# A change to a kernel

A Trainium2 kernel in raw Bass. Each change is traced through the code before it is run; then its result is given, and at the end why.

## The inputs

From the reference program:

~~~python
kernel_name = 'mk_lm_tower_d1_tok_ids1024_r4_21d450'
~~~

The reference program's inputs, by name, type and shape:

~~~text
x: int32 [32, 256]
L0_tok_codebook: float32 [2048, 256]
L0_tok_W1: float32 [256, 1024]
L0_tok_b1: float32 [1024]
L0_tok_W2: float32 [1024, 256]
L0_tok_b2: float32 [256]
L0_attn_q_w: float32 [1024, 256]
L0_attn_k_w: float32 [256, 256]
L0_attn_v_w: float32 [256, 256]
L0_attn_o_w: float32 [256, 1024]
L0_attn_dw_r: float32 [256, 1, 7]
L0_attn_pw_r: float32 [256, 256]
L0_attn_dw_i: float32 [256, 1, 7]
L0_attn_pw_i: float32 [256, 256]
L0_attn_gate_w: float32 [256, 256]
L0_attn_alpha_raw: float32 [1]
L0_ffn_gate_weight: float32 [64, 256]
L0_ffn_e_bias: float32 [64]
L0_ffn_w1: float32 [64, 128, 256]
L0_ffn_w2: float32 [64, 256, 128]
L0_ffn_w3: float32 [64, 128, 256]
L0_ffn_shared_gate: float32 [256, 256]
L0_ffn_shared_up: float32 [256, 256]
L0_ffn_shared_down: float32 [256, 256]
~~~

## The kernel

This version passes the check below. Parts that the changes do not touch are left out, as marked.

~~~python
from contextlib import ExitStack
import numpy as np
import concourse.bass as bass
from concourse import mybir
F32 = mybir.dt.float32
F16 = mybir.dt.float16
I32 = mybir.dt.int32
ALU = mybir.AluOpType
ACT = mybir.ActivationFunctionType
AX = mybir.AxisListType.X
P = 128
B, N, D = 32, 256, 256
T = B * N
TILES = T // P
DH = D // P
CODES, HID = 2048, 1024
HC = HID // P
CHUNK = 64
BINS = CHUNK // 2 + 1
LOW = 4
HIGH = BINS - LOW
TAPS = 7
PAD = TAPS - 1
LOWC = 2 * 2 * LOW
SPEC = LOWC + 2 * 2 * HIGH
NH, NKV, HD = 16, 4, 64
GROUPS = TILES // 8
E, TOPK, NG, TG, FF, CAP = 64, 8, 8, 4, 128, 256
HALVES = CAP // P
XW = D + E
SCALE = 2.5
NEG = -1.0e30
COUNT_MAX = 512.0
TRASH = T
CREDIT = 2
def finished(eng, sem, step):
    eng.wait_ge(sem, step + (1 + CREDIT))
def pool_finished(pool, k, sem, step):
    finished(pool, sem, step)
    pool.sem_inc(k.pool_waited, 1)
class Kept:
    pass
class Chain:
    def __init__(self, eng, sem):
        self.eng, self.sem, self.n = eng, sem, 0
    def mark(self, ins):
        ins.then_inc(self.sem, 1)
        self.n += 1
        return self.n
    def reach(self, n):
        self.eng.wait_ge(self.sem, n)
    def link(self, ins):
        self.reach(self.mark(ins))
    def restart(self):
        self.reach(self.n)
        self.eng.sem_clear(self.sem)
        self.n = 0
# ... lines 58 to 93 left out
    before = (np.arange(NG)[None, :] < np.arange(NG)[:, None]).astype(float)
# ... lines 95 to 104 left out
def build(nc, d, out, sizes):
    ctx = ExitStack()
    with ctx:
        def sb(name, shape, dt=F32):
            return ctx.enter_context(nc.sbuf_tensor(name, shape, dt))
        def sem(name):
            return ctx.enter_context(nc.semaphore(name))
        k = Kept()
        k.dve_chain, k.act_chain, k.pool_chain = sem("dve_chain"), sem("act_chain"), sem("pool_chain")
        k.table = nc.dram_tensor("code_table", [CODES, 2 * D], F32)
        k.token_rows = nc.dram_tensor("token_rows", [T, XW], F32)
# ... lines 116 to 120 left out
        def part(n):
            at[0] += n
            return k.const[:, at[0] - n:at[0]]
# ... lines 124 to 146 left out
class Stage:
    def __init__(self, nc, tag):
        self.nc, self.tag, self.ctx = nc, tag, ExitStack()
    def __enter__(self):
        return self
    def __exit__(self, *a):
        return self.ctx.__exit__(*a)
    def sb(self, name, shape, dt=F32):
        return self.ctx.enter_context(self.nc.sbuf_tensor(f"{self.tag}_{name}", shape, dt))
    def bank(self, name, dt=F32):
        return self.ctx.enter_context(self.nc.psum_tensor(f"{self.tag}_ps_{name}", [P, 512], dt))
    def banks(self, name, n):
        return self.ctx.enter_context(self.nc.psum_tensor(f"{self.tag}_ps_{name}", [P, n, 512], F32))
    def sems(self, names):
        return [self.ctx.enter_context(self.nc.semaphore(f"{self.tag}_{n}")) for n in names.split()]
    def block(self):
        return self.ctx.enter_context(self.nc.Block())
def stage_a(nc, d, k):
    with Stage(nc, "a") as st:
# ... lines 166 to 173 left out
        def zpart(n):
            used[0] += n
            return k.z[:, used[0] - n:used[0]]
# ... lines 177 to 232 left out
        def _(act):
            act.wait_ge(w_loaded, 16 * 4)
            with act.Fori(0, 4) as g:
                for h in range(HC):
                    finished(act, up_done, g * HC + h)
                    if h == 0:
                        finished(act, down_done, g * 4 - 1)
                    nc.scalar.activation(hid[:, h, :], up[h % 2][:, :], ACT.Gelu_apprx_tanh,
                                         bias=b1[:, h:h + 1]).then_inc(gelu_done, 1)
            act.wait_ge(c_loaded, 16 * 5)
            nc.scalar.activation(k.alpha[:, 0:1], k.alpha_raw[:, :], ACT.Sigmoid)
        @block.gpsimd
        def _(pool):
            pool.wait_ge(c_loaded, 16 * 5)
            with pool.Fori(0, 8) as i:
                for par in range(2):
                    pool_finished(pool, k, var_ready, 2 * i + par)
                    nc.gpsimd.tensor_tensor(rstd[par], veps[par], k.cols[:, 4:5], ALU.pow).then_inc(rstd_ready, 1)
        @block.vector
        def _(dve):
            ch = Chain(dve, k.dve_chain)
            dve.wait_ge(w_loaded, 16 * 4)
            with dve.Fori(0, 4) as g:
                for r in range(4):
                    m, row = g * 4 + r, rows[r % 2]
                    finished(dve, down_done, m)
                    dve.wait_ge(row_stored[r % 2], g * 32 + 16 * (r // 2 + 1))
                    nc.vector.tensor_tensor(row[:, D:2 * D], down[r % 2][:, 0:D], b2, ALU.add).then_inc(row_read, 1)
                    finished(dve, row_read, m)
                    ch.link(nc.vector.bn_stats(stats, row[:, D:2 * D]))
                    ch.link(nc.vector.bn_aggr(mv[r % 2], stats))
                    nc.vector.tensor_scalar(veps[r % 2], mv[r % 2][:, 1:2], 1e-5, None, ALU.add).then_inc(var_ready, 1)
                    finished(dve, rstd_ready, m)
                    ch.link(nc.vector.tensor_scalar(row[:, 0:D], row[:, D:2 * D], mv[r % 2][:, 0:1], rstd[r % 2],
                                                    ALU.subtract, ALU.mult))
                    nc.vector.tensor_tensor(row[:, D:2 * D], row[:, 0:D], row[:, D:2 * D], ALU.add).then_inc(row_ready, 1)
                ch.restart()
def stage_b(nc, d, k):
    with Stage(nc, "b") as st:
# ... lines 272 to 294 left out
        BATCHES, PAIRS = B, B // 2
        @block.sync
        def _(sp):
            for s in stages:
                sp.sem_inc(s, CREDIT)
            sp.dma_start(pw[:, :, :, :], d["pw_T"].rearrange("r (c p) n -> p r c n", p=P)).then_inc(w_loaded, 16)
            sp.dma_start(gate_w[:, :, :], d["gate_wT"].rearrange("(c p) n -> p c n", p=P)).then_inc(w_loaded, 16)
            sp.dma_start(dw[:, :, :, :], d["dw"].rearrange("p (r c t) -> p r c t", r=2, c=DH)).then_inc(w_loaded, 16)
        @block.gpsimd
        def _(pool):
            def gather(s, slot):
                nc.gpsimd.tensor_copy(tile_idx[slot][:, :], k.idx[:, bass.ds(s * 2, 2)]).then_inc(idx_ready, 1)
                pool.wait_ge(idx_ready, s + 1)
                pool.sem_inc(k.pool_waited, 1)
                for t in range(2):
                    nc.gpsimd.indirect_dma_start(rows[slot][:, t, :], None, k.table[:, :],
                                                 bass.IndirectOffsetOnAxis(ap=tile_idx[slot][:, t:t + 1], axis=0),
                                                 bounds_check=CODES - 1).then_inc(rows_gathered[slot], 16)
            def keep(s, slot, rounds):
                pool.wait_ge(rows_gathered[slot], rounds)
                pool.sem_inc(k.pool_waited, 1)
                nc.gpsimd.tensor_copy(k.z[:, bass.ds(s * 2 * D, 2 * D)].rearrange("p (t n) -> p t n", t=2),
                                      rows[slot][:, :, D:2 * D]).then_inc(kept, 1)
                pool_finished(pool, k, kept, s)
                pool_finished(pool, k, dft_done, s)
            def z_add(s, slot):
                pool_finished(pool, k, summed, s)
                nc.gpsimd.tensor_tensor(k.z[:, bass.ds(s * 2 * D, 2 * D)], k.z[:, bass.ds(s * 2 * D, 2 * D)],
                                        total[slot % 2][:, :], ALU.add).then_inc(z_done, 1)
            def step(i, c, more=True):
                s = 4 * i + c
                slot = (c + 2) % 4
                if more or c + 2 < 8:
                    keep(s + 2, slot, i * 32 + 32 * ((c + 2) // 4 + 1))
                if more or c + 6 < 8:
                    gather(s + 6, slot)
                z_add(s, c % 4)
# ... lines 332 to 343 left out
        def _(pe):
            def spectrum(i, c):
                s, slot = 4 * i + c, c % 4
                pe.wait_ge(rows_gathered[slot], i * 32 + 32 * (c // 4 + 1))
                finished(pe, high_copied, s - 1)
                for c in range(DH):
                    for t in range(2):
                        x = rows[slot][:, t, c * P:(c + 1) * P]
                        nc.tensor.matmul(spec_ps[:, c, t * LOWC:(t + 1) * LOWC], x, k.dft[:, 0:LOWC], start=True, stop=True)
                        to = spec_ps[:, c, 2 * LOWC:2 * SPEC].rearrange("p (r t n) -> p r t n", r=2, t=2)[:, :, t, :]
                        mm = nc.tensor.matmul(to, x, k.dft[:, LOWC:SPEC].rearrange("p (r n) -> p r n", r=2),
                                              start=True, stop=True)
                mm.then_inc(dft_done, 1)
            def gate_up(s):
                finished(pe, low_copied, s)
                finished(pe, gate_ready, s - 1)
                for o in range(DH):
                    for c in range(DH):
                        mean = k.low_T[:, c, bass.ds(s * 2 * LOWC, 2 * LOWC)].rearrange("p (q n) -> p q n", n=2 * LOW)[:, :, 0]
                        mm = nc.tensor.matmul(gate_ps[:, o * 4:(o + 1) * 4], gate_w[:, c, o * P:(o + 1) * P], mean,
                                              start=c == 0, stop=c == DH - 1)
                mm.then_inc(gate_mm, 1)
            def gate_turn(s, par):
                finished(pe, gate_ready, s)
                finished(pe, gate_copied, s - 1)
                for t in range(2):
                    for o in range(DH):
                        q = (o * 2 + t) * 2
                        mm = nc.tensor.transpose(turn_ps[:, t * D + o * P:t * D + (o + 1) * P],
                                                 spread[par][:, q:q + 2, :].rearrange("p a n -> p (a n)"), k.ident)
                mm.then_inc(gate_turned, 1)
            def mixing(s, u, pair, pair_par):
                if u == 0:
                    finished(pe, gelu_done, pair)
                finished(pe, mixed_copied, s - 2)
                for r in range(2):
                    for c in range(DH):
                        mm = nc.tensor.matmul(mix_ps[0:4 * HIGH, u, r * D:(r + 1) * D], act_in[pair_par][:, c, r, u, :],
                                              pw[:, r, c, :], start=c == 0, stop=c == DH - 1)
                mm.then_inc(mixed, 1)
            def inverse(s, u):
                finished(pe, mixed_copied, s)
                finished(pe, summed, s - 2)
                for t in range(2):
                    for r in range(2):
                        mm = nc.tensor.matmul(back_ps[:, u, t * D:(t + 1) * D], k.idft_high[:, r, t, :], mix[u][:, r, :],
                                              start=r == 0, stop=r == 1)
                mm.then_inc(back_mm, 1)
            def body(i, j, last=PAIRS):
                pair, s = 2 * i + j, 4 * i + 2 * j
                if last > 2:
                    spectrum(i, 2 * j + 4)
                mixing(s, 0, pair, j % 2)
                if last > 1:
                    gate_up(s + 2)
                if last > 2:
                    spectrum(i, 2 * j + 5)
                mixing(s + 1, 1, pair, j % 2)
                if last > 1:
                    gate_turn(s + 2, 0)
                inverse(s, 0)
                if last > 1:
                    gate_up(s + 3)
                inverse(s + 1, 1)
                if last > 1:
                    gate_turn(s + 3, 1)
# ... lines 410 to 422 left out
        def _(act):
            def unpack(s, u, pair, pair_par):
                finished(act, dft_done, s)
                nc.scalar.activation(k.low_T[:, :, bass.ds(s * 2 * LOWC, 2 * LOWC)], spec_ps[:, :, 0:2 * LOWC],
                                     ACT.Copy).then_inc(low_copied, 1)
                finished(act, conv_done, pair - 2)
                for c in range(DH):
                    ins = nc.scalar.activation(high[pair_par][:, c, :, u, :, PAD:],
                                               spec_ps[:, c, 2 * LOWC:2 * SPEC].rearrange("p (r q l) -> p r q l", r=2, l=HIGH),
                                               ACT.Copy)
                ins.then_inc(high_copied, 1)
            def tap0(s, pair, pair_par):
                finished(act, high_copied, s)
                finished(act, gelu_done, pair - 2)
                for c in range(DH):
                    for r in range(2):
                        last = nc.scalar.activation(conv[pair_par][:, c, r, :, :],
                                                    high[pair_par][:, c, r, :, :, 0:HIGH].rearrange("p u q l -> p (u q) l"),
                                                    ACT.Copy, scale=dw[:, r, c, 0:1])
                last.then_inc(first_tap, 1)
            def gate_fn(s, u):
                finished(act, gate_mm, s)
                finished(act, gate_turned, s - 2)
                nc.scalar.activation(spread[u][:, :, :], gate_ps[:, 0:DH * 4].unsqueeze(2).to_broadcast([P, DH * 4, CHUNK]),
                                     ACT.Tanh, scale=0.5 / CHUNK).then_inc(gate_ready, 1)
            def gate_copy(s, slot, first=False):
                finished(act, gate_turned, s)
                if not first:
                    finished(act, summed, s - 4)
                nc.scalar.activation(gate[slot][:, :], turn_ps[:, :], ACT.Copy).then_inc(gate_copied, 1)
            def gelu(pair, pair_par, first=False):
                finished(act, conv_done, pair)
                if not first:
                    finished(act, mixed, pair * 2 - 3)
                nc.scalar.activation(act_in[pair_par][:, :, :, :, :].rearrange("p c r u n -> p (c r u n)"),
                                     conv[pair_par][:, :, :, :, :].rearrange("p c r q l -> p (c r q l)"), ACT.Gelu
                                     ).then_inc(gelu_done, 1)
            def mix_copy(s, u):
                finished(act, mixed, s)
                finished(act, back_mm, s - 2)
                nc.scalar.activation(mix[u][:, :, :].rearrange("p r n -> p (r n)"), mix_ps[0:4 * HIGH, u, :],
                                     ACT.Copy).then_inc(mixed_copied, 1)
            def body(i, j, last=PAIRS):
                pair, s, nxt = 2 * i + j, 4 * i + 2 * j, (2 * j + 2) % 4
                if last > 2:
                    unpack(s + 4, 0, pair + 2, j % 2)
                mix_copy(s, 0)
                if last > 2:
                    unpack(s + 5, 1, pair + 2, j % 2)
                if last > 1:
                    gate_fn(s + 2, 0)
                mix_copy(s + 1, 1)
                if last > 2:
                    tap0(s + 5, pair + 2, j % 2)
                if last > 1:
                    gate_copy(s + 2, nxt)
                    gate_fn(s + 3, 1)
                    gate_copy(s + 3, nxt + 1)
                    gelu(pair + 1, (j + 1) % 2)
# ... lines 482 to 498 left out
        def _(dve):
# ... lines 500 to 516 left out
            def sum_up(s, slot):
                finished(dve, back_mm, s)
                finished(dve, gate_copied, s)
                finished(dve, z_done, s - 2)
                nc.vector.scalar_tensor_tensor(out=total[slot % 2][:, :], in0=gate[slot][:, :], scalar=1.0,
                                               in1=back_ps[:, slot % 2, :], op0=ALU.add, op1=ALU.mult).then_inc(summed, 1)
            def body(i, j, last=PAIRS):
                pair, s = 2 * i + j, 4 * i + 2 * j
                if last > 1:
                    convolve(pair + 1, (j + 1) % 2)
                for u in range(2):
                    sum_up(s + u, (2 * j + u) % 4)
# ... lines 529 to 539 left out
            for j in range(2):
                body(rounds, j, last=2 - j)
            ch.restart()
def stage_c(nc, d, k):
    with Stage(nc, "c") as st:
# ... lines 545 to 567 left out
        INV = 1.0 / float(np.sqrt(HD))
        @block.sync
        def _(sp):
            for s in stages:
                sp.sem_inc(s, CREDIT)
            for w, name in ((q_w, "q_T"), (k_w, "k_T"), (v_w, "v_T"), (o_w, "o_T")):
                sp.dma_start(w[:, :, :], d[name].rearrange("(c p) n -> p c n", p=P)).then_inc(w_loaded, 16)
        @block.gpsimd
        def _(pool):
            with pool.Fori(0, GROUPS) as g:
                pool_finished(pool, k, kv_mm, g - 1)
                nc.gpsimd.tensor_copy(rows[:, :, :], k.low_T[:, :, bass.ds(g * P, P)]).then_inc(rows_ready, 1)
# ... lines 580 to 662 left out
        def _(dve):
            ch = Chain(dve, k.dve_chain)
            with dve.Fori(0, GROUPS) as g:
# ... lines 666 to 668 left out
                for n in range(4):
                    finished(dve, scores_mm, g * 4 + n)
                    finished(dve, turned, g * 4 + (n - 4) if n == 3 else g * 4 - 1)
                    ch.link(nc.vector.tensor_tensor(prob[:, n, :, :], psB[:, n, :].rearrange("p (i n) -> p i n", i=4),
                                                    k.mask.unsqueeze(1).to_broadcast([P, 4, P]), ALU.add))
                    ch.link(nc.vector.tensor_reduce(top[:, n, :], prob[:, n, :, :], AX, ALU.max))
                    nc.vector.tensor_scalar(shift[:, n, :], top[:, n, :], -INV, None, ALU.mult).then_inc(max_ready, 1)
                for n in range(4):
                    finished(dve, exp_done, g * 4 + n)
                    ch.link(nc.vector.reciprocal(rinv[:, n, :], rsum[:, n, :]))
                    nc.vector.tensor_tensor(prob[:, n, :, :], prob[:, n, :, :],
                                            rinv[:, n, :].unsqueeze(2).to_broadcast([P, 4, P]), ALU.mult
                                            ).then_inc(normed, 1)
                for n in range(2, 4):
# ... lines 683 to 694 left out
def stage_d(nc, d, k, out):
    QT = 4
    STEPS = TILES // QT
    QE = QT * E
    with Stage(nc, "d") as st:
# ... lines 700 to 720 left out
        biased = st.sb("biased", [P, QE])
        m1, n1 = st.sb("m1", [P, QT * NG * 4]), st.sb("n1", [P, QT * NG * 4])
        m2, n2, l2 = (st.sb(n, [P, QT * NG * 2]) for n in ("m2", "n2", "l2"))
        m3, n3, l3 = (st.sb(n, [P, QT * NG]) for n in ("m3", "n3", "l3"))
        ge, gt = st.sb("ge", [P, QT, NG * NG]), st.sb("gt", [P, QT, NG * NG])
        best = st.sb("best", [P, QT, 8])
        taken = st.sb("taken", [P, QE])
        sel = st.sb("sel", [P, QE], F16)
        sel_sum = st.sb("sel_sum", [P, E])
        before = st.sb("before", [P, E], F16)
# ... lines 731 to 761 left out
        def _(pool):
            pool.wait_ge(k.trash_zeroed, 1)
            pool.dma_start(out[T:T + CAP, :].rearrange("(t p) n -> p t n", p=P),
                           k.zeros.rearrange("p (t n) -> p t n", t=HALVES)).then_inc(k.trash_stored, 16)
            with pool.Fori(0, STEPS) as s:
                pool_finished(pool, k, var_ready, s)
                pool_finished(pool, k, x_ready, s - 1)
                nc.gpsimd.tensor_tensor(rstd[:, :], veps[:, :], k.cols[:, 4:5].to_broadcast([P, QT]), ALU.pow
                                        ).then_inc(pow_done, 1)
                pool_finished(pool, k, pow_done, s)
                nc.gpsimd.tensor_tensor(shift[:, :], neg_mean[:, :], rstd[:, :], ALU.mult).then_inc(rstd_ready, 1)
            pool.wait_ge(k.trash_stored, 16)
        @block.tensor
        def _(pe):
            def low_bins(i, c):
                s = 2 * i + c
                finished(pe, h_ready, s - 1)
                for t in range(QT):
                    mm = nc.tensor.matmul(low_ps[:, t // 2, t % 2 * D:(t % 2 + 1) * D], k.idft_low[:, QT * (c % 2) + t, :],
                                          k.att[:, bass.ds((i + c // 2) * D, D)], start=True, stop=True)
                mm.then_inc(low_mm, 1)
            def turn(s, par):
                finished(pe, x_ready, s)
                finished(pe, out_ready, s - 2)
                for t in range(QT):
                    for c in range(DH):
                        mm = nc.tensor.transpose(x_ps[:, c, t * P:(t + 1) * P], x[par][:, t, c * P:(c + 1) * P], k.ident)
                mm.then_inc(turned, 1)
            def routing(s, par):
                finished(pe, xT_ready, s)
                finished(pe, scores_ready, s - 1)
                for t in range(QT):
                    for c in range(DH):
                        mm = nc.tensor.matmul(route_ps[:, t * E:(t + 1) * E], xT[par][:, c, t * P:(t + 1) * P], route[:, c, :],
                                              start=c == 0, stop=c == DH - 1)
                mm.then_inc(route_mm, 1)
            def up(s, par, f):
                finished(pe, hidden_ready, s * 2 + (f - 1))
                for ps, o in ((gate_ps, 0), (up_ps, D)):
                    for c in range(DH):
                        mm = nc.tensor.matmul(ps[:, :], shared[:, c, o + f * P:o + (f + 1) * P], xT[par][:, c, :],
                                              start=c == 0, stop=c == DH - 1)
                mm.then_inc(up_mm, 1)
            def down_product(s):
                finished(pe, hidden_ready, s * 2 + 1)
                for t in range(QT):
                    for f in range(2):
                        mm = nc.tensor.matmul(x_ps[:, t // 2, t % 2 * D:(t % 2 + 1) * D], hidden[f][:, t * P:(t + 1) * P],
                                              down[:, f, :], start=f == 0, stop=f == 1)
                mm.then_inc(down_mm, 1)
            def count(s):
                finished(pe, chosen, s)
                finished(pe, total_ready, s - 1)
                finished(pe, counted, s - 1)
                for t in range(QT):
                    to = count_ps[:, t * E:(t + 1) * E]
                    nc.tensor.matmul(to, k.ones, before[:, :], start=True, stop=False)
                    for u in range(t):
                        nc.tensor.matmul(to, k.ones, sel[:, u * E:(u + 1) * E], start=False, stop=False)
                    mm = nc.tensor.matmul(to, k.tri, sel[:, t * E:(t + 1) * E], start=False, stop=True)
                mm.then_inc(counts_mm, 1)
            def body(i, par, last=STEPS):
                s, nxt = 2 * i + par, 1 - par
                up(s, par, 1)
                if last > 1:
                    turn(s + 1, nxt)
                    routing(s + 1, nxt)
                count(s)
                down_product(s)
                if last > 1:
                    up(s + 1, nxt, 0)
                if last > 2:
                    low_bins(i, par + 2)
            pe.wait_ge(w_loaded, 16 * 4)
            pe.wait_ge(counts_zeroed, 2)
            low_bins(0, 0)
            turn(0, 0)
            low_bins(0, 1)
            routing(0, 0)
            up(0, 0, 0)
            rounds = STEPS // 2 - 1
            with pe.Fori(0, rounds) as i:
                for par in range(2):
                    body(i, par)
            for par in range(2):
                body(rounds, par, last=2 - par)
        @block.scalar
        def _(act):
            def normalise(i, c):
                s, par = 2 * i + c, c % 2
                finished(act, rstd_ready, s)
                act.wait_ge(rows_stored[par], 16 * i + 16 * (c // 2 + 1))
                for t in range(QT):
                    ins = nc.scalar.activation(x[par][:, t, 0:D], h[par][:, t, :], ACT.Identity, scale=rstd[:, t:t + 1],
                                               bias=shift[:, t:t + 1])
                ins.then_inc(x_ready, 1)
            def turn_copy(s, par):
                finished(act, turned, s)
                finished(act, up_mm, 2 * s - 3)
                nc.scalar.activation(xT[par][:, :, :].rearrange("p c n -> p (c n)"),
                                     x_ps[:, :, :].rearrange("p c n -> p (c n)"), ACT.Copy).then_inc(xT_ready, 1)
            def score(s, par, first=False):
                finished(act, route_mm, s)
                finished(act, rows_ready, s - 2)
                nc.scalar.activation(scores[par][:, :], route_ps[:, 0:QE], ACT.Sigmoid).then_inc(scores_ready, 1)
            def silu_fn(s, f):
                finished(act, up_mm, s * 2 + f)
                finished(act, hidden_ready, s * 2 + (f - 2))
                nc.scalar.activation(silu[f][:, :], gate_ps[:, :], ACT.Silu).then_inc(silu_done, 1)
            def body(i, par, more=True):
                s, nxt = 2 * i + par, 1 - par
                silu_fn(s, 1)
                if more:
                    normalise(i, par + 1)
                    turn_copy(s + 1, nxt)
                    score(s + 1, nxt)
                    silu_fn(s + 1, 0)
            normalise(0, 0)
            finished(act, turned, 0)
            nc.scalar.activation(xT[0][:, :, :].rearrange("p c n -> p (c n)"),
                                 x_ps[:, :, :].rearrange("p c n -> p (c n)"), ACT.Copy).then_inc(xT_ready, 1)
            score(0, 0)
            silu_fn(0, 0)
            rounds = STEPS // 2 - 1
            with act.Fori(0, rounds) as i:
                for par in range(2):
                    body(i, par)
            for par in range(2):
                body(rounds, par, more=par == 0)
        @block.vector
        def _(dve):
            ch = Chain(dve, k.dve_chain)
            def tt(o, a, b, op):
                return nc.vector.tensor_tensor(o, a, b, op)
            def token_norm(s, par):
                finished(dve, low_mm, s)
                finished(dve, rstd_ready, s - 1)
                finished(dve, out_ready, s - 2)
                for b in range(2):
                    ch.mark(tt(h[par][:, 2 * b:2 * b + 2, :].rearrange("p t n -> p (t n)"), low_ps[:, b, :],
                               k.z[:, bass.ds(s * QT * D + b * 2 * D, 2 * D)], ALU.add))
                ch.reach(ch.n)
                for t in range(QT):
                    ch.mark(nc.vector.bn_stats(stats[:, t, :], h[par][:, t, :]))
                ch.reach(ch.n)
                for t in range(QT):
                    ch.mark(nc.vector.bn_aggr(mv[:, t, :], stats[:, t, :]))
                ch.reach(ch.n)
                nc.vector.tensor_scalar(neg_mean[:, :], mv[:, :, 0], -1.0, None, ALU.mult).then_inc(h_ready, 1)
                nc.vector.tensor_scalar(veps[:, :], mv[:, :, 1], 1e-5, None, ALU.add).then_inc(var_ready, 1)
            def choose(s, par):
                finished(dve, scores_ready, s)
                ch.link(tt(biased[:, :].rearrange("p (t e) -> p t e", t=QT), scores[par][:, :].rearrange("p (t e) -> p t e", t=QT),
                           bias[:, :].unsqueeze(1).to_broadcast([P, QT, E]), ALU.add))
                v = biased[:, :].rearrange("p (g a) -> p g a", a=2)
                ch.mark(tt(m1[:, :], v[:, :, 0], v[:, :, 1], ALU.max))
                ch.link(tt(n1[:, :], v[:, :, 0], v[:, :, 1], ALU.min))
                for (m, n), (mo, no, lo) in (((m1, n1), (m2, n2, l2)), ((m2, n2), (m3, n3, l3))):
                    mm, nn = (q[:, :].rearrange("p (g a) -> p g a", a=2) for q in (m, n))
                    ch.mark(tt(mo[:, :], mm[:, :, 0], mm[:, :, 1], ALU.max))
                    ch.mark(tt(lo[:, :], mm[:, :, 0], mm[:, :, 1], ALU.min))
                    ch.link(tt(no[:, :], nn[:, :, 0], nn[:, :, 1], ALU.max))
                    ch.link(tt(no[:, :], no[:, :], lo[:, :], ALU.max))
                ch.link(tt(m3[:, :], m3[:, :], n3[:, :], ALU.add))
                gs = m3[:, :].rearrange("p (t g) -> p t g", t=QT)
                for t in range(QT):
                    other = gs[:, t, :].unsqueeze(1).to_broadcast([P, NG, NG])
                    own = gs[:, t, :].unsqueeze(2).to_broadcast([P, NG, NG])
                    ch.mark(tt(ge[:, t, :].rearrange("p (g o) -> p g o", g=NG), other, own, ALU.is_ge))
                    ch.mark(tt(gt[:, t, :].rearrange("p (g o) -> p g o", g=NG), other, own, ALU.is_gt))
                ch.reach(ch.n)
                for q, a in ((ge, 0), (gt, 1)):
                    ch.mark(tt(q[:, :, :], q[:, :, :], k.tie[:, a, :, :].rearrange("p g o -> p (g o)").unsqueeze(1)
                               .to_broadcast([P, QT, NG * NG]), ALU.mult))
                ch.reach(ch.n)
                ch.link(tt(ge[:, :, :], ge[:, :, :], gt[:, :, :], ALU.add))
                ch.link(nc.vector.tensor_reduce(l3[:, :], ge[:, :, :].rearrange("p t (g o) -> p (t g) o", g=NG), AX, ALU.add))
                ch.link(nc.vector.tensor_scalar(l3[:, :], l3[:, :], float(TG), None, ALU.is_lt))
                ch.link(tt(biased[:, :].rearrange("p (g e) -> p g e", e=E // NG),
                           biased[:, :].rearrange("p (g e) -> p g e", e=E // NG),
                           l3[:, :].unsqueeze(2).to_broadcast([P, QT * NG, E // NG]), ALU.mult))
                for t in range(QT):
                    ch.mark(nc.vector.max(best[:, t, :], biased[:, t * E:(t + 1) * E]))
                ch.reach(ch.n)
                for t in range(QT):
                    ch.mark(nc.vector.match_replace(taken[:, t * E:(t + 1) * E], best[:, t, :],
                                                    biased[:, t * E:(t + 1) * E], NEG))
                ch.reach(ch.n)
                finished(dve, counts_mm, s - 1)
                tt(sel[:, :], taken[:, :], biased[:, :], ALU.not_equal).then_inc(chosen, 1)
                finished(dve, chosen, s)
            def weights(s, par):
                w = x[par][:, :, D:XW]
                ch.link(tt(w, scores[par][:, :].rearrange("p (t e) -> p t e", t=QT), sel[:, :].rearrange("p (t e) -> p t e", t=QT),
                           ALU.mult))
                ch.link(nc.vector.tensor_reduce(wsum[:, :], w, AX, ALU.add))
                ch.link(nc.vector.tensor_scalar(wsum[:, :], wsum[:, :], 1e-20, None, ALU.add))
                ch.link(nc.vector.reciprocal(winv[:, :], wsum[:, :]))
                nc.vector.scalar_tensor_tensor(out=w, in0=w, scalar=SCALE, in1=winv[:, :].unsqueeze(2).to_broadcast([P, QT, E]),
                                               op0=ALU.mult, op1=ALU.mult).then_inc(rows_ready, 1)
            def act_mul(s, f):
                finished(dve, silu_done, s * 2 + f)
                finished(dve, down_mm, s - 1)
                tt(hidden[f][:, :], up_ps[:, :], silu[f][:, :], ALU.mult).then_inc(hidden_ready, 1)
            def result(i, par):
                s = 2 * i + par
                finished(dve, down_mm, s)
                dve.wait_ge(out_stored[par], 16 * i + 16)
                for b in range(2):
                    ins = tt(res[par][:, 2 * b:2 * b + 2, :].rearrange("p t n -> p (t n)"), x_ps[:, b, :],
                             h[par][:, 2 * b:2 * b + 2, :].rearrange("p t n -> p (t n)"), ALU.add)
                ins.then_inc(out_ready, 1)
            def count(s):
                finished(dve, counts_mm, s)
                to = k.counts[:, 1:].rearrange("p (e t) -> p t e", e=E)[:, bass.ds(s * QT, QT), :]
                nc.vector.tensor_scalar(to, count_ps[:, 0:QE].rearrange("p (t e) -> p t e", t=QT), COUNT_MAX, None, ALU.min
                                        ).then_inc(counted, 1)
                ch.link(nc.vector.tensor_reduce(sel_sum[:, :], sel[:, :].rearrange("p (t e) -> p e t", t=QT), AX, ALU.add))
                tt(before[:, :], before[:, :], sel_sum[:, :], ALU.add).then_inc(total_ready, 1)
            ch.link(nc.vector.memset(k.zeros, 0.0))
            nc.vector.memset(before[:, :], 0.0).then_inc(counts_zeroed, 1)
            nc.vector.memset(k.counts[:, 0:1], 0.0).then_inc(counts_zeroed, 1)
            nc.vector.memset(l3[:, :], 0.0).then_inc(k.trash_zeroed, 1)
            ch.restart()
            dve.wait_ge(w_loaded, 16 * 4)
            def body(i, par, more=True):
                s = 2 * i + par
                if more:
                    token_norm(s + 1, 1 - par)
                act_mul(s, 0)
                choose(s, par)
                act_mul(s, 1)
                weights(s, par)
                result(i, par)
                count(s)
            token_norm(0, 0)
            ch.restart()
            rounds = STEPS // 2 - 1
            with dve.Fori(0, rounds) as i:
                for par in range(2):
                    body(i, par)
                ch.restart()
            for par in range(2):
                body(rounds, par, more=par == 0)
            ch.restart()
def stage_e(nc, d, k, out):
    PAIRS, LEAD, AHEAD, ROUND = E // 2, 4, 3, 4
    LOOPS = (PAIRS - LEAD) // 2
    with Stage(nc, "e") as st:
        w_loaded = st.sems("w_loaded0 w_loaded1 w_loaded2 w_loaded3")
        gathered = st.sems("gathered0 gathered1 gathered2 gathered3")
        added = st.sems("added0 added1")
        gi_ready, si_ready = st.sems("gi_ready si_ready")
        stages = st.sems("indices_ready counts_mm counts_copied bounds_ready tile_found picked compared turned xT_ready "
                         "gate_mm up_mm gate_ready hidden_ready down_mm weights_ready scaled")
        (indices_ready, counts_mm, counts_copied, bounds_ready, tile_found, picked, compared, turned, xT_ready,
# ... lines 1018 to 1038 left out
        def seen(s_sems, i, c):
            return s_sems[c % ROUND], 32 * i + 32 * (c // ROUND + 1)
        @block.sync
        def _(sp):
            for s in stages:
                sp.sem_inc(s, CREDIT)
            def load(i, c):
                sp.dma_start(w[c][:, :], d["experts"][bass.ds(ROUND * i + c, 1), :, :].rearrange("a p n -> p (a n)")
                             ).then_inc(w_loaded[c], 16)
            for c in range(ROUND):
                load(0, c)
            with sp.Fori(1, E // ROUND) as i:
                for c in range(ROUND):
                    finished(sp, down_mm, ROUND * i + (c - ROUND))
                    load(i, c)
        @block.gpsimd
        def _(pool):
            def gather(i, c):
# ... lines 1057 to 1065 left out
                for hf in range(HALVES):
                    nc.gpsimd.indirect_dma_start(x[slot][:, hf, :], None, k.token_rows[:, :],
                                                 bass.IndirectOffsetOnAxis(ap=gi[slot][:, hf:hf + 1], axis=0),
                                                 bounds_check=T - 1).then_inc(gathered[slot], 16)
            def add(i, c):
                s, par = ROUND * i + c, c % 2
                nc.gpsimd.tensor_copy(si[par][:, :], k.scatter_idx[:, bass.ds(s, 1), :].rearrange("p a h -> p (a h)")
# ... lines 1073 to 1079 left out
                for hf in range(HALVES):
                    nc.gpsimd.indirect_dma_start(out[:, :], bass.IndirectOffsetOnAxis(ap=si[par][:, hf:hf + 1], axis=0),
                                                 y[par][:, hf, :], None, bounds_check=T + CAP - 1, compute_op=ALU.add
                                                 ).then_inc(added[par], 16)
            for c in range(AHEAD):
                gather(0, c)
            for c in range(ROUND):
                gather(0, c + AHEAD)
                add(0, c)
            with pool.Fori(1, LOOPS) as i:
                for c in range(ROUND):
                    gather(i, c + AHEAD)
                    add(i, c)
            for c in range(2 * ROUND):
                if c + AHEAD < 2 * ROUND:
                    gather(LOOPS, c + AHEAD)
                add(LOOPS, c)
            for s in added:
                pool.wait_ge(s, 32 * (E // 2))
        @block.tensor
        def _(pe):
            def columns(q):
                finished(pe, counts_copied, q - 1)
                now = k.counts[:, bass.ds(q * P + 1, P)]
                last = k.counts[:, bass.ds(q * P, P)]
                nc.tensor.matmul(col_ps[:, 0:P], now, k.ident16, start=True, stop=True)
                nc.tensor.matmul(col_ps[:, P:P + 1], last, k.ident16[:, P - 1:P], start=True, stop=True
                                 ).then_inc(counts_mm, 1)
            def pick(q):
                finished(pe, tile_found, q)
                finished(pe, counts_copied, q)
                finished(pe, compared, q - 1)
                for e in range(2):
                    rows = slice(e * TILES, (e + 1) * TILES)
                    for hf in range(HALVES):
                        one = hot[rows, hf * P:(hf + 1) * P]
                        nc.tensor.matmul(pick_ps[:, e, hf * P:(hf + 1) * P], one, cts[rows, :], start=True, stop=True)
                        mm = nc.tensor.matmul(pick_ps[:, e, CAP + hf:CAP + hf + 1], one, k.tile_col[rows, :],
                                              start=True, stop=True)
                mm.then_inc(picked, 1)
            def turn(i, c):
                s, slot, par = ROUND * i + c, c % ROUND, c % 2
                pe.wait_ge(*seen(gathered, i, c))
                finished(pe, xT_ready, s - 2)
                for hf in range(HALVES):
                    for h in range(DH):
                        mm = nc.tensor.transpose(x_ps[par][:, h * CAP + hf * P:h * CAP + (hf + 1) * P],
                                                 x[slot][:, hf, h * P:(h + 1) * P], k.ident)
                mm.then_inc(turned, 1)
            def expand(i, c):
                s, slot, par = ROUND * i + c, c % ROUND, c % 2
                finished(pe, xT_ready, s)
                finished(pe, hidden_ready, s - 1)
                pe.wait_ge(w_loaded[slot], 16 * i + 16 * (c // ROUND + 1))
                for m, (ps, done) in enumerate(((gate_ps, gate_mm), (up_ps, up_mm))):
                    for h in range(DH):
                        mm = nc.tensor.matmul(ps[:, 0:CAP], w[slot][:, m * D + h * FF:m * D + (h + 1) * FF], xT[par][:, h, :],
                                              start=h == 0, stop=h == DH - 1)
                    mm.then_inc(done, 1)
            def contract(i, c):
                s, slot, par = ROUND * i + c, c % ROUND, c % 2
                finished(pe, hidden_ready, s)
                finished(pe, scaled, s - 1)
                for hf in range(HALVES):
                    mm = nc.tensor.matmul(down_ps[:, hf * D:(hf + 1) * D], hidden[par][:, hf * P:(hf + 1) * P],
                                          w[slot][:, 2 * D:3 * D], start=True, stop=True)
                mm.then_inc(down_mm, 1)
            def body(i, c, slots=True, more=True):
                if more:
                    turn(i, c + 1)
                if slots:
                    (columns if c % 2 == 0 else pick)(2 * i + (c // 2 + LEAD))
                contract(i, c)
                if more:
                    expand(i, c + 1)
            for q in range(LEAD):
# ... lines 1156 to 1162 left out
            for c in range(2 * ROUND):
                body(LOOPS, c, slots=False, more=c < 2 * ROUND - 1)
        @block.scalar
        def _(act):
            def column_copies(q):
                finished(act, counts_mm, q)
                finished(act, tile_found, q - 1)
                nc.scalar.activation(bounds[:, 0:1], col_ps[:, P - 1:P], ACT.Copy)
                nc.scalar.activation(bounds[:, 1:2], col_ps[:, P:P + 1], ACT.Copy, scale=k.cols[:, 5:6]
                                     ).then_inc(bounds_ready, 1)
                finished(act, picked, q - 1)
                nc.scalar.activation(cts[:, :], col_ps[:, 0:P], ACT.Copy).then_inc(counts_copied, 1)
            def turn_copy(s, par):
                finished(act, turned, s)
                finished(act, up_mm, s - 2)
                nc.scalar.activation(xT[par][:, :, :].rearrange("p c n -> p (c n)"), x_ps[par][:, :], ACT.Copy
                                     ).then_inc(xT_ready, 1)
            def gate_fn(s, par):
                finished(act, gate_mm, s)
                finished(act, hidden_ready, s - 2)
                nc.scalar.activation(gate[par][:, :], gate_ps[:, 0:CAP], ACT.Silu).then_inc(gate_ready, 1)
            def scale(i, c):
                s, par = ROUND * i + c, c % 2
                finished(act, down_mm, s)
                finished(act, weights_ready, s)
                if not (isinstance(s, int) and s < 2):
                    act.wait_ge(added[par], 64 * i + 32 * (c // 2))
                for hf in range(HALVES):
                    ins = nc.scalar.activation(y[par][:, hf, :], down_ps[:, hf * D:(hf + 1) * D], ACT.Copy,
                                               scale=wcol[par][:, hf:hf + 1])
                ins.then_inc(scaled, 1)
            def body(i, c, slots=True, more=True):
                s = ROUND * i + c
                if more:
                    turn_copy(s + 1, (c + 1) % 2)
                if slots and c % 2 == 0:
                    column_copies(2 * i + (c // 2 + LEAD))
                scale(i, c)
                if more:
                    gate_fn(s + 1, (c + 1) % 2)
            for q in range(LEAD):
# ... lines 1204 to 1211 left out
            for c in range(2 * ROUND):
                body(LOOPS, c, slots=False, more=c < 2 * ROUND - 1)
        @block.vector
        def _(dve):
            ch = Chain(dve, k.dve_chain)
            def find_tile(q):
                finished(dve, bounds_ready, q)
                finished(dve, picked, q - 1)
                ch.link(nc.vector.tensor_scalar(hot[:, :], k.slot_row, bounds[:, 1:2], None, ALU.is_ge))
                nc.vector.scalar_tensor_tensor(out=hot[:, :], in0=k.slot_row, scalar=bounds[:, 0:1],
                                               in1=hot[:, :], op0=ALU.is_lt, op1=ALU.mult).then_inc(tile_found, 1)
            def find_token(q):
                finished(dve, picked, q)
                for hf in range(HALVES):
                    ch.mark(nc.vector.tensor_scalar(below[:, :, hf, :], pick_ps[:, :, hf * P:(hf + 1) * P],
                                                    k.cols[:, hf:hf + 1], None, ALU.is_le))
                ch.reach(ch.n)
                ch.link(nc.vector.tensor_reduce(fine[:, :], below[:, :, :, :].rearrange("p e h n -> p (e h) n"), AX, ALU.add))
                ch.mark(nc.vector.tensor_scalar(empty[:, :], fine[:, :], P - 0.5, None, ALU.is_ge))
                nc.vector.scalar_tensor_tensor(out=token[:, :].rearrange("p (e h) -> p e h", e=2),
                                               in0=pick_ps[:, :, CAP:CAP + HALVES], scalar=float(P),
                                               in1=fine[:, :].rearrange("p (e h) -> p e h", e=2),
                                               op0=ALU.mult, op1=ALU.add).then_inc(compared, 1)
                finished(dve, compared, q)
                ch.reach(ch.n)
                pair = token[:, :].rearrange("p (e h) -> p e h", e=2)
                ch.mark(nc.vector.tensor_copy(k.gather_idx[:, bass.ds(2 * q, 2), :], pair))
                ch.link(nc.vector.tensor_tensor(empty[:, :].rearrange("p (e h) -> p e h", e=2),
                                                empty[:, :].rearrange("p (e h) -> p e h", e=2),
                                                k.cols[:, 2:4].unsqueeze(1).to_broadcast([P, 2, HALVES]), ALU.mult))
                nc.vector.tensor_tensor(k.scatter_idx[:, bass.ds(2 * q, 2), :], pair,
                                        empty[:, :].rearrange("p (e h) -> p e h", e=2), ALU.add).then_inc(indices_ready, 1)
            def weight_columns(i, c):
                s, slot, par = ROUND * i + c, c % ROUND, c % 2
                dve.wait_ge(*seen(gathered, i, c))
                finished(dve, scaled, s - 2)
                nc.vector.tensor_copy(wcol[par][:, :], x[slot][:, :, bass.ds(s + D, 1)].rearrange("p h a -> p (h a)")
                                      ).then_inc(weights_ready, 1)
            def act_mul(i, c):
                s, par = ROUND * i + c, c % 2
                finished(dve, gate_ready, s)
                finished(dve, down_mm, s - 2)
                finished(dve, up_mm, s)
                nc.vector.tensor_tensor(hidden[par][:, :], up_ps[:, 0:CAP], gate[par][:, :], ALU.mult
                                        ).then_inc(hidden_ready, 1)
            def body(i, c, slots=True, more=True):
                if more:
                    weight_columns(i, c + 1)
                if slots:
                    (find_tile if c % 2 == 0 else find_token)(2 * i + (c // 2 + LEAD))
                if more:
                    act_mul(i, c + 1)
            for q in range(LEAD):
                find_tile(q)
                find_token(q)
            weight_columns(0, 0)
            act_mul(0, 0)
            ch.restart()
            with dve.Fori(0, LOOPS) as i:
# ... lines 1271 to 1273 left out
            for c in range(2 * ROUND):
                body(LOOPS, c, slots=False, more=c < 2 * ROUND - 1)
            ch.restart()
_IN = [("x", [P, TILES], I32), ("codes_T", [D, CODES], F32), ("tok_W1", [D, HID], F32), ("tok_b1", [P, HC], F32),
# ... lines 1278 to 1282 left out
def kernel(x, L0_tok_codebook, L0_tok_W1, L0_tok_b1, L0_tok_W2, L0_tok_b2, L0_attn_q_w, L0_attn_k_w, L0_attn_v_w,
# ... lines 1284 to 1289 left out
    def c(a):
        return _np.ascontiguousarray(a)
    def a_(a):
        return _np.asarray(a)
# ... lines 1294 to 1312 left out
    for name, shape, dt in _IN:
        assert list(arrays[name].shape) == shape, (name, arrays[name].shape)
        d[name] = nc.dram_tensor(f"in_{name}", shape, dt, kind="ExternalInput").ap()
    for name in ("c_f32", "c_high", "c_f16"):
        a = arrays[name]
        d[name] = nc.dram_tensor(f"in_{name}", a.shape, mybir.dt.from_np(a.dtype), kind="ExternalInput").ap()
    out = nc.dram_tensor("out_rows", [T + CAP, D], F32, kind="ExternalOutput")
# ... lines 1320 to 1323 left out
~~~

## The check

Each version is built for the chip and then run in the instruction-level simulator with its race detector on. The run must end, and the outputs must be finite and agree with the reference within bounds. A version can fail by a data race, a semaphore race, a deadlock, NaN or inf, wrong values, a read of memory that it has not written, or a refusal by the build. The simulator fills memory that was never written with NaN and refuses most reads of bytes that still belong to an earlier tile.

## Change 1, to the kernel above

~~~diff
--- before.py
+++ after.py
@@ -823,15 +823,16 @@
             def body(i, par, last=STEPS):
                 s, nxt = 2 * i + par, 1 - par
                 up(s, par, 1)
+                if last > 2:
+                    low_bins(i, par + 2)
                 if last > 1:
                     turn(s + 1, nxt)
+                if last > 1:
                     routing(s + 1, nxt)
+                down_product(s)
                 count(s)
-                down_product(s)
                 if last > 1:
                     up(s + 1, nxt, 0)
-                if last > 2:
-                    low_bins(i, par + 2)
             pe.wait_ge(w_loaded, 16 * 4)
             pe.wait_ge(counts_zeroed, 2)
             low_bins(0, 0)
@@ -870,9 +871,10 @@
                 nc.scalar.activation(silu[f][:, :], gate_ps[:, :], ACT.Silu).then_inc(silu_done, 1)
             def body(i, par, more=True):
                 s, nxt = 2 * i + par, 1 - par
+                if more:
+                    normalise(i, par + 1)
                 silu_fn(s, 1)
                 if more:
-                    normalise(i, par + 1)
                     turn_copy(s + 1, nxt)
                     score(s + 1, nxt)
                     silu_fn(s + 1, 0)
@@ -909,7 +911,7 @@
                 ch.reach(ch.n)
                 nc.vector.tensor_scalar(neg_mean[:, :], mv[:, :, 0], -1.0, None, ALU.mult).then_inc(h_ready, 1)
                 nc.vector.tensor_scalar(veps[:, :], mv[:, :, 1], 1e-5, None, ALU.add).then_inc(var_ready, 1)
-            def choose(s, par):
+            def rank_groups(s, par):
                 finished(dve, scores_ready, s)
                 ch.link(tt(biased[:, :].rearrange("p (t e) -> p t e", t=QT), scores[par][:, :].rearrange("p (t e) -> p t e", t=QT),
                            bias[:, :].unsqueeze(1).to_broadcast([P, QT, E]), ALU.add))
@@ -924,18 +926,19 @@
                     ch.link(tt(no[:, :], no[:, :], lo[:, :], ALU.max))
                 ch.link(tt(m3[:, :], m3[:, :], n3[:, :], ALU.add))
                 gs = m3[:, :].rearrange("p (t g) -> p t g", t=QT)
-                for t in range(QT):
-                    other = gs[:, t, :].unsqueeze(1).to_broadcast([P, NG, NG])
-                    own = gs[:, t, :].unsqueeze(2).to_broadcast([P, NG, NG])
-                    ch.mark(tt(ge[:, t, :].rearrange("p (g o) -> p g o", g=NG), other, own, ALU.is_ge))
-                    ch.mark(tt(gt[:, t, :].rearrange("p (g o) -> p g o", g=NG), other, own, ALU.is_gt))
+                other = gs.unsqueeze(2).to_broadcast([P, QT, NG, NG])
+                own = gs.unsqueeze(3).to_broadcast([P, QT, NG, NG])
+                ch.mark(tt(ge[:, :, :].rearrange("p t (g o) -> p t g o", g=NG), other, own, ALU.is_ge))
+                ch.mark(tt(gt[:, :, :].rearrange("p t (g o) -> p t g o", g=NG), other, own, ALU.is_gt))
                 ch.reach(ch.n)
                 for q, a in ((ge, 0), (gt, 1)):
                     ch.mark(tt(q[:, :, :], q[:, :, :], k.tie[:, a, :, :].rearrange("p g o -> p (g o)").unsqueeze(1)
                                .to_broadcast([P, QT, NG * NG]), ALU.mult))
                 ch.reach(ch.n)
                 ch.link(tt(ge[:, :, :], ge[:, :, :], gt[:, :, :], ALU.add))
-                ch.link(nc.vector.tensor_reduce(l3[:, :], ge[:, :, :].rearrange("p t (g o) -> p (t g) o", g=NG), AX, ALU.add))
+                ch.mark(nc.vector.tensor_reduce(l3[:, :], ge[:, :, :].rearrange("p t (g o) -> p (t g) o", g=NG), AX, ALU.add))
+            def choose(s, par):
+                ch.reach(ch.n)
                 ch.link(nc.vector.tensor_scalar(l3[:, :], l3[:, :], float(TG), None, ALU.is_lt))
                 ch.link(tt(biased[:, :].rearrange("p (g e) -> p g e", e=E // NG),
                            biased[:, :].rearrange("p (g e) -> p g e", e=E // NG),
@@ -986,11 +989,12 @@
             dve.wait_ge(w_loaded, 16 * 4)
             def body(i, par, more=True):
                 s = 2 * i + par
+                act_mul(s, 0)
                 if more:
                     token_norm(s + 1, 1 - par)
-                act_mul(s, 0)
+                rank_groups(s, par)
+                act_mul(s, 1)
                 choose(s, par)
-                act_mul(s, 1)
                 weights(s, par)
                 result(i, par)
                 count(s)
~~~

### Trace

1. The hunks, in order.
 - PE `body`: `low_bins(i, par + 2)` moves from last to right after `up(s, par, 1)`; `down_product(s)` moves ahead of `count(s)`. Touches `low_ps`, `x_ps`, `count_ps`, semaphores `low_mm`, `down_mm`, `counts_mm`.
 - ACT `body`: `normalise(i, par + 1)` moves ahead of `silu_fn(s, 1)`. Touches `x`, `h`, `x_ready`, `silu`, `silu_done`.
 - DVE `choose` is split into `rank_groups` and `choose`; the per-`t` compares become two 4-D instructions on `ge`, `gt`; the reduce into `l3` is marked, and reached at the start of `choose`.
 - DVE `body`: order becomes `act_mul(s,0)`, `token_norm(s+1)`, `rank_groups`, `act_mul(s,1)`, `choose`, `weights`, `result`, `count`.

2. Wait arithmetic. `finished(eng, sem, step)` waits for step+3, and each stage semaphore starts at CREDIT = 2, so it means that increment number `step` (from 0) has arrived. STEPS = 64/4 = 16; `rounds` = 7, so the loop covers s = 0..13, then tails s = 14 (last=2) and s = 15 (last=1).

3. PE `low_bins(i, par+2)` has s' = 2i+par+2 = s+2 and waits `h_ready` at s'-1 = s+1. That increment comes from `token_norm(s+1)` on DVE. Formerly `low_bins(s+2)` sat at the end of PE's body s; now it precedes `turn(s+1)`. DVE's `token_norm(s+1)` waits: `low_mm` s+1 (issued in PE body s-1, or in the prologue for 0 and 1), `rstd_ready` s, `out_ready` s-1. Before it in DVE body s is `act_mul(s,0)`: `silu_done` 2s, `down_mm` s-1. All belong to earlier PE work: `up(s,0)` and `down_product(s-1)` are in PE body s-1. So `h_ready` s+1 is reachable while PE stands at `low_bins`.

4. Does PE at `up(s, par, 1)` block? It waits `hidden_ready` 2s, from DVE `act_mul(s,0)`, now first in the DVE body. It needs `silu_done` 2s from ACT `silu_fn(s,0)`, last in ACT body s-1 (prologue for s = 0). ACT `silu_fn(s,0)` waits `up_mm` 2s and `hidden_ready` 2s-2. These precede.

5. ACT body s: `normalise(s+1)` waits `rstd_ready` s+1, from Pool, which needs `var_ready` s+1 (DVE `token_norm(s+1)`) and `x_ready` s. It also waits `rows_stored[par]`, whose sync code is left out; 16·i+16·(c//2+1) with c = par+1 is unchanged. `rows_stored` rests on `rows_ready` for row s-1, from `weights(s-1)` on DVE, in body s-1, before this body. Then `silu_fn(s,1)` waits `up_mm` 2s+1 (PE `up(s,1)`, now before `low_bins`) and `hidden_ready` 2s-1.
   Cycle question: does anything feeding `rstd_ready` s+1 need `silu_done` 2s+1? DVE `token_norm(s+1)` follows only `act_mul(s,0)`, not `act_mul(s,1)`. No cycle here. DVE `act_mul(s,1)` waits `silu_done` 2s+1, and ACT gets there after `normalise`.

6. Next the chain through `rank_groups(s)`: `scores_ready` s from ACT `score(s)`, in ACT body s-1. Fine. `act_mul(s,1)` then `hidden_ready` 2s+1. `choose(s)` waits `counts_mm` s-1 (PE body s-1), then `chosen`. PE: `turn(s+1)` waits `x_ready` s+1 and `out_ready` s-1; `routing(s+1)` waits `xT_ready` s+1, from ACT `turn_copy(s+1)`, which waits `turned` s+1 and `up_mm` 2s-1; and `scores_ready` s. Then `down_product(s)` waits `hidden_ready` 2s+1. `count(s)` waits `chosen` s, `total_ready` s-1, `counted` s-1. `up(s+1,0)` waits `hidden_ready` 2s+1. DVE `result` waits `down_mm` s, then DVE `count` waits `counts_mm` s. `weights` lies between `choose` and `result`. ACT `score(s+1)` waits `route_mm` s+1 and `rows_ready` s-1. `silu_fn(s+1,0)` waits `up_mm` 2s+2, and `hidden_ready` 2s. Everything resolves; no wait points forward.

7. Does moving `down_product(s)` before `count(s)` expose `x_ps`? `x_ps` is written by `turn(s+1)`, read by ACT `turn_copy(s+1)`, then overwritten by `down_product(s)`. What holds the overwrite until the copy is over? `routing(s+1)` waits `xT_ready` s+1 earlier in the PE queue, so it holds for s ≤ 14. For s = 15 there is no `turn`; the preceding `x_ps` reader is `result(14)`, with `out_ready` 14. `down_product(15)` waits `hidden_ready` 31 (`act_mul(15,1)` in DVE body 15, after `result(14)` in DVE order). Is `result(14)` complete by then? PE `up`/`down` wait an increment of a later VectorE instruction; ScalarE and VectorE queues are strict FIFO, and between them DVE linked to later marks. In DVE body 15, `rank_groups` links come after `count(14)`; formerly `hidden_ready` 31 sat in the same place relative to `result(14)`. Completion in order follows from FIFO execution, with many waited instructions between. Semaphore-wise, a vector-clock detector needs engine completion order or an observed wait. `count(14)`'s `finished(dve, counts_mm, 14)` gives nothing on this. The former `count(15)` waited `chosen` 15 likewise from a later DVE instruction; same type of edge. In-order completion of the one DVE queue is the support in both orders.

8. `low_ps` with the earlier `low_bins(s+2)`: its reader is `token_norm(s+1)`, two `tt` adds reached by `ch.reach(ch.n)` before stats and `h_ready`. Closed by `finished(pe, h_ready, s - 1)` in `low_bins`. `low_ps`'s banks against others: its declaration is unprinted, but it is a separate tensor from `x_ps`; bank sharing is not changed.

9. `k.att` and `idft_low` indices in `low_bins` are unchanged: i + c//2 for `k.att` and QT * (c % 2) + t for `idft_low`, with c = 2, 3.

10. `h` buffers. `token_norm(s+1)` writes `h[1-par]`, last read by `result(s-1)` (`out_ready` s-1 waited) and by ACT `normalise(s-1)`, finished before `x_ready` s-1. That order is carried by Pool's `x_ready` s wait feeding `rstd_ready`, or by `down_mm` s-1. `finished(dve, rstd_ready, s - 1)` remains. `neg_mean`/`veps` are overwritten after `rstd_ready` s. Closed.
    `rstd`/`shift` are overwritten by Pool after `x_ready` s-1 in its own wait. Closed.

11. `x[1-par]` in `normalise(s+1)`: previous readers are `turn(s-1)` and the store of rows s-1. `rows_stored` covers the store. For `turn(s-1)`, ACT waited `turned` s-1 in `turn_copy(s-1)`. The first use of `x[1]`, s = 0: a wait of 16·0+16·1 with c = 1 gives 16, presumably pre-credited by the unprinted sync lines; unchanged.

12. `silu` and `gate_ps`: `silu_fn(s,1)` writes `silu[1]`, read by `act_mul(s-1,1)`: `hidden_ready` 2s-1 waited. `up(s,1)` overwrites `gate_ps`, read by `silu_fn(s,0)`: `hidden_ready` 2s implies `silu_done` 2s. `up(s+1,0)` waits `hidden_ready` 2s+1. Good. `hidden[f]` is overwritten by `act_mul(s,f)` after `down_mm` s-1. Good.
    `xT[nxt]` is overwritten by `turn_copy(s+1)` after `up_mm` 2s-1, that is `up(s-1,1)`; `routing(s-1)` is earlier on PE.

13. The broadcast operands. `gs` is [P, 4, 8]; `unsqueeze(2)` gives [P,4,1,8] → [P,4,8,8], indexed (t,g,o) = gs[t,o]; `unsqueeze(3)` gives gs[t,g]. That matches old `other` and `own`. Output `p t (g o) -> p t g o` matches. Dims: partition plus three free. Is it legal? `s3s3d3_tt` has three 3-D patterns, which suggests counting. The ISA layout is 4-D in general; `tensor_tensor` patterns are named 3-D. Does 3-D include the partition? The Trainium skill says an operand is one start address and step/num pairs, with partitions in `num_active_channels`, so 3-D means three free dims. Output t,g,o is contiguous. `other` has steps (8,0,1), `own` (8,1,0): three free dims each, which fits. Existing ACT operands such as `high[...][:, c, :, u, :, PAD:]` also have three free dims.

14. `l3` split. `rank_groups` marks the reduce into `l3`; then `act_mul(s,1)` runs, touching `hidden[1]`, `up_ps`, `silu[1]`; `choose` opens with `ch.reach(ch.n)`, n unchanged since. `l3` was earlier `lo` scratch for the second level, consumed by a linked `tt`. No reader lies between. `biased` persists and is untouched in between. `ge`/`gt` marks are reached before the multiply.
    Chain count: `restart` at each loop end reaches ch.n first; Python n after both `par` matches the machine. All marks are inside the loop, so the two-body count is the same every trip. The tail continues from 0 after `ch.restart()`, ends with another.

15. `sel` and `before`. `choose(s)` writes `sel` after `counts_mm` s-1. `count(s)` on DVE updates `before` after `counts_mm` s, and PE's next `count` waits `total_ready` s. `sel` reads by `weights(s-1)` and `sel_sum` precede: `weights` linked, `sel_sum` linked. `scores[par]` is overwritten by `score(s+2)` after `rows_ready` s. Closed. `count_ps` reader: `counted` s-1.

16. `result(s)` reads `x_ps` while PE may write next: `turn(s+2)` waits `out_ready` s. `turn(s+1)` in body s is before `down_product(s)`. Does `low_bins(s+2)` ahead of `turn` touch `x_ps`? No.

17. Weighing. The riskiest new access is `down_product` over `x_ps` without `count` ahead of it; `finished(pe, xT_ready, s)` in `routing` closes it, and `hidden_ready` 31 in the last trip. The wait graph has no cycle, and the 4-D compares keep the values. The remaining doubt is the builder's dimension rule for the broadcast compares and the left-out sync lines. The forecast is a pass.

Verdict before the run: it passes the check (chance of passing: 83 in 100).

### Result

The version passed the check.

## Why change 1 passed

A near version failed with a data race:

~~~text
PsumBankConflict: PSUM bank conflict (core 0): PE WRITE(d_ps_x) and the earlier Activation READ(d_ps_x) both use PSUM bank 2, partitions 0-31, and nothing orders them: the earlier instruction is Activation instruction #478 and engine PE is only synchronized with Activation instructions through #477.
Prior Instruction I-2401 : ACT Activation wait:S[d_up_mm]>=R[Activation_tmp_2398] out=[dt.float32@d_xT1_set:[[1024, 128], [1, 1024]]] in=[dt.float32@d_ps_x_set:[[1024, 128], [1, 1024]], 0, 1, 0] func=ActivationFunctionType.Copy  update:S[d_xT_ready]++1
[cut]
~~~

From that version to this one:

~~~diff
--- before.py
+++ after.py
@@ -828,7 +828,7 @@
                 if last > 1:
                     turn(s + 1, nxt)
-                down_product(s)
                 if last > 1:
                     routing(s + 1, nxt)
+                down_product(s)
                 count(s)
                 if last > 1:
~~~

The place that could most easily have broken is `x_ps`. `turn(s + 1, nxt)` writes it, ScalarE's `turn_copy(s + 1, nxt)` reads it into `xT`, and `down_product(s)` then overwrites it. `down_product` itself waits only `finished(pe, hidden_ready, s * 2 + 1)`. That traces back through `act_mul(s, 1)` to `silu_fn(s, 1)`, which stands in front of `turn_copy` on ScalarE, so it says nothing of the copy. The order comes from `finished(pe, xT_ready, s)` in `routing(s + 1, nxt)`, which the passing version puts before `down_product(s)` on the same queue.

The near version puts `down_product(s)` before `routing`. The message names the pair: a PE write of `d_ps_x` against the read by Activation #478, `I-2401`, which writes `d_xT1` and increments `d_xT_ready`: `turn_copy`. PE was synchronized only through #477, likely `silu_fn(s, 1)`.

The rule is in the message and in the Trainium skill's PSUM page: two engines touching one bank and quadrant must be ordered. The starting kernel was protected by the same wait, since `routing` preceded `count` and `down_product`. The last trip has no `turn`; there the earlier reader is `result(14)`.

On a chip. No chip run of this version is shown, and a pass in the simulator leaves that open.

The trace in hindsight. The forecast was right. Step 7 decided it, by asking what holds `down_product` until the copy is over and naming the `xT_ready` wait in `routing`; the near version's message confirms that line. One false step: step 10 says the order is "carried by Pool's `x_ready` s wait feeding `rstd_ready`". `token_norm(s+1)` waits `rstd_ready` s, and Pool's step s waits `x_ready` s-1, which is exactly the read that must be over. Step 11 assumed pre-credited stores from left-out lines, and steps 8 and 13 leaned on an unprinted declaration and an inference about 3-D patterns. The pass settles these for the build and simulator.

To carry over. When matmuls that reuse a PSUM tensor move ahead of another PE step, check whether that step held the only wait for the tensor's last reader. A wait on an earlier instruction of the reader's engine does not cover the read.
